# A change to a kernel

A Trainium2 kernel in raw Bass for eight cores. Each change is traced through the code before it is run; then its result is given, and at the end why.

## The inputs

From the reference program:

~~~python
kernel_name = 'mk_seq_preln_d1_jaxref_1024_432f44'
def setup_inputs(seed: int = 0):
    np.random.seed(seed)
    _w = jnp.asarray
    def _L0_attn_setup():
        import jax, jax.numpy as jnp
        import numpy as np
        B, T, D = (4, 4096, 1024)
        def _rmsnorm(y, w):
            return y * jax.lax.rsqrt(jnp.mean(y * y, axis=-1, keepdims=True) + 1e-06) * w
        key = jax.random.key(seed)
        ks = jax.random.split(key, 6)
        std = np.sqrt(2.0 / D).astype(np.float32)
        return {'x': jax.random.normal(ks[0], (B, T, D), dtype=jnp.float32), 'Wr': jax.random.normal(ks[1], (D, D), dtype=jnp.float32) * std, 'Wk': jax.random.normal(ks[2], (D, D), dtype=jnp.float32) * std, 'Wv': jax.random.normal(ks[3], (D, D), dtype=jnp.float32) * std, 'Wo': jax.random.normal(ks[4], (D, D), dtype=jnp.float32) * std, 'decay': jnp.ones((D,), dtype=jnp.float32) * 0.99, 'ln_w': jnp.ones((D,), dtype=jnp.float32)}
    _L0_attn_in = _L0_attn_setup()
    def _L0_ffn_setup():
        import jax, jax.numpy as jnp
        import numpy as np
        ALPHA = 1.0
        key = jax.random.key(seed)
        ks = jax.random.split(key, 7)
        B, S, IN, OUT = (8, 8192, 1024, 1024)
        RANK, DDIM, UDIM = (4, 100, 50)
        return {'hidden_states': jax.random.normal(ks[0], (B, S, IN), dtype=jnp.float32), 'W': jax.random.normal(ks[1], (OUT, IN), dtype=jnp.float32) * 0.02, 'b': jax.random.normal(ks[2], (OUT,), dtype=jnp.float32) * 0.02, 'lora_down': jax.random.normal(ks[3], (RANK, DDIM), dtype=jnp.float32) * 0.1, 'lora_up': jax.random.normal(ks[4], (UDIM, RANK), dtype=jnp.float32) * 0.1, 'down_aux': jax.random.normal(ks[5], (DDIM, IN), dtype=jnp.float32) * 0.03, 'up_aux': jax.random.normal(ks[6], (OUT, UDIM), dtype=jnp.float32) * 0.03}
    _L0_ffn_in = _L0_ffn_setup()
    _d = {
        "L0_attn_x": _L0_attn_in["x"],
        "L0_attn_Wr": _L0_attn_in["Wr"],
        "L0_attn_Wk": _L0_attn_in["Wk"],
        "L0_attn_Wv": _L0_attn_in["Wv"],
        "L0_attn_Wo": _L0_attn_in["Wo"],
        "L0_attn_decay": _L0_attn_in["decay"],
        "L0_attn_ln_w": _L0_attn_in["ln_w"],
        "L0_ffn_W": _L0_ffn_in["W"],
        "L0_ffn_b": _L0_ffn_in["b"],
        "L0_ffn_lora_down": _L0_ffn_in["lora_down"],
        "L0_ffn_lora_up": _L0_ffn_in["lora_up"],
        "L0_ffn_down_aux": _L0_ffn_in["down_aux"],
        "L0_ffn_up_aux": _L0_ffn_in["up_aux"],
    }
    _x0 = _d["L0_attn_x"]
    _d["L0_attn_x"] = jax.random.normal(jax.random.fold_in(jax.random.key(seed), 1), (4, 4096, 1024), dtype=_x0.dtype)
    del _x0
    return _d
~~~

## The kernel

This version passes the check below. Parts that the changes do not touch are left out, as marked.

~~~python
import numpy as np
import contextlib
import ml_dtypes
import concourse.bass as bass
import concourse.mybir as mybir
from concourse.bass_utils import run_bass_kernel_spmd
F32 = mybir.dt.float32
BF16 = mybir.dt.bfloat16
AF = mybir.ActivationFunctionType
ALU = mybir.AluOpType
B, T, D = 4, 4096, 1024
HALF = 2048
LN_CAP = 23.025850929940457
NP, NO, NG = 16, 32, 16
def build_nc():
    nc = bass.Bass("TRN2", target_bir_lowering=False)
    def dram(name, shape, kind="ExternalInput"):
        return nc.dram_tensor(name, shape, F32, kind=kind).ap()
    x_own = dram("x_own", [HALF, D])
    x_pre = dram("x_pre", [HALF, D])
    Wk_h = dram("WkT", [8, 128, D])
    Wv_h = dram("WvT", [8, 128, D])
# ... lines 23 to 31 left out
    id_h = nc.dram_tensor("ident", [128, 128], BF16, kind="ExternalInput").ap()
    out_h = dram("out", [HALF, D], kind="ExternalOutput")
    with contextlib.ExitStack() as stk:
        def sb(name, shape, dtype):
            return stk.enter_context(nc.sbuf_tensor(name, shape, dtype))
        def sem(name):
            return stk.enter_context(nc.semaphore(name))
        WK = sb("WK", [128, 8192], BF16)
        WV = sb("WV", [128, 8192], BF16)
        WR = sb("WR", [128, 8192], BF16)
        WO = sb("WO", [128, 8192], BF16)
        WF = sb("WF", [128, 8192], BF16)
# ... lines 44 to 47 left out
        XT = [sb(f"XT{k}", [128, D], F32) for k in range(3)]
        X1 = [sb(f"X1_{k}", [128, D], F32) for k in range(3)]
        XR = [sb(f"XR{k}", [128, D], F32) for k in range(2)]
        ET = [sb(f"ET{k}", [128, 1024], F32) for k in range(2)]
        KP = sb("KP", [128, 1024], F32)
        STA = [sb(f"STA{k}", [128, 512], F32) for k in range(2)]
        TH = [sb(f"TH{k}", [128, 512], F32) for k in range(2)]
        iota = sb("iota", [128, 1024], F32)
        bb = sb("bb", [128, D], F32)
        ident = sb("ident_t", [128, 128], BF16)
        junk = sb("junk", [128, 128], F32)
        warm = sb("warm", [128, 512], BF16)
        cst = sb("cst_t", [128, 24], F32)
        e8 = sb("e8", [128, 8], F32)
# ... lines 62 to 81 left out
        PS = stk.enter_context(nc.psum_tensor("PS", [128, 8 * 512], F32))
# ... lines 83 to 86 left out
        d_cst = sem("d_cst")
        d_x = [sem(f"d_x{k}") for k in range(8)]
        d_wk = [sem(f"d_wk{k}") for k in range(8)]
        d_wv = [sem(f"d_wv{k}") for k in range(8)]
        d_wr = [sem(f"d_wr{k}") for k in range(8)]
        d_wf = [sem(f"d_wf{k}") for k in range(2)]
        d_wo = [sem(f"d_wo{k}") for k in range(2)]
        d_lora = sem("d_lora")
        d_bb = sem("d_bb")
        d_id = sem("d_id")
        d_xr = [sem(f"d_xr{k}") for k in range(4)]
        d_st = [sem(f"d_st{k}") for k in range(5)]
        p_k, p_v, p_r = sem("p_k"), sem("p_v"), sem("p_r")
        p_s, p_o, p_f, p_m = sem("p_s"), sem("p_o"), sem("p_f"), sem("p_m")
        p_t, p_t2 = sem("p_t"), sem("p_t2")
        v_pro = sem("v_pro")
        v_kc = sem("v_kc")
        v_bn, v_mv, v_ve = sem("v_bn"), sem("v_mv"), sem("v_ve")
        v_bn2, v_mv2, v_ve2 = sem("v_bn2"), sem("v_mv2"), sem("v_ve2")
        v_sq = sem("v_sq")
        v_uk, v_uv = sem("v_uk"), sem("v_uv")
        v_car = sem("v_car")
        v_st, v_cc, v_y = sem("v_st"), sem("v_cc"), sem("v_y")
        v_ss, v_x1, v_oa, v_out = sem("v_ss"), sem("v_x1"), sem("v_oa"), sem("v_out")
        v_m = sem("v_m")
        a_pro = sem("a_pro")
        a_e, a_th = sem("a_e"), sem("a_th")
        a_ap, a_ev = sem("a_ap"), sem("a_ev")
        a_ap2, a_ev2 = sem("a_ap2"), sem("a_ev2")
        g_init = sem("g_init")
        g_wo = sem("g_wo")
        g_rs, g_nb, g_rs2, g_nb2 = sem("g_rs"), sem("g_nb"), sem("g_rs2"), sem("g_nb2")
        g_inv = sem("g_inv")
        g_out = sem("g_out")
        block = stk.enter_context(nc.Block())
        def bank(k, n=1):
            return PS[:, k * 512:(k + n) * 512]
        def lnT_chunk(c):
            q, r = (c // 4) % 4, c % 4
            v = lnT[:, q * 4096:(q + 1) * 4096].rearrange("p (k t) -> p k t", k=8)
            return v[:, :, r * 128:(r + 1) * 128]
        def ln2T_chunk(g):
            s = g % 2
            return ln2T[:, s * 1024:(s + 1) * 1024].rearrange("p (k t) -> p k t", k=8)
        def y_tile(b, m):
            o = (b % 2) * 4096 + m * 512
            return yT[:, o:o + 512]
        def y_chunk(g, m):
            o = ((g // 4) % 2) * 4096 + m * 512 + (g % 4) * 128
            return yT[:, o:o + 128]
        def x_tile(c):
            if c < 8:
                return (XT + X1 + XR)[c]
            return XT[(c - 8) % 3]
        def x_sem(c):
            if c < 8:
                return d_x[c], 16
            return d_x[(c - 8) % 3], 16 * ((c - 8) // 3 + 2)
        def lnc_of(c):
            return lnc[c % 4] if c < 24 else lnc[c % 2]
        def turn_bank(c):
            k = (1, 5, 3, 7)[c % 4] if c < 8 else 6 + c % 2 if c < 23 else 1
            return bank(k).bitcast(BF16)
        def turns_of(n):
            return {3: (8, 9), 4: (10,), 5: (11,), 6: (12,), 7: (13, 14), 8: (15,),
                    }.get(n, (7 + n,) if n > 8 else ())
        def own_chunk(i):
            if i == 0:
                return 23
            return 24 + i // 2 if i < 16 and i % 2 == 1 else None
        def e_own(i):
            s = i % 4
            return ET[s // 2][:, (s % 2) * 512:(s % 2 + 1) * 512]
        def kp_own(i):
            return KP[:, (i % 2) * 512:(i % 2 + 1) * 512]
        def o_bank(g):
            return 6 if g in (13, 15) else 2
        def f_bank(g):
            return {13: 2, 15: 6}.get(g, 4)
        def turn2_bank(g):
            return bank(5 if g < 12 else 1).bitcast(BF16)
        def sq_place(g):
            return bank(4 if g <= 12 else 0)[:, 0:128]
        def x1_of(g):
            return {14: XT[2], 15: KP}.get(g, X1[g % 3])
        def xr_of(g):
            return XT[g - 14] if g >= 14 else XR[g % 2]
        def xr_sem(g):
            return (d_xr[g - 12], 16) if g >= 14 else (d_xr[g % 2], 16 * (g // 2 + 1))
        def st_sem(g):
            return d_st[g - 11] if g >= 14 else d_st[g % 3]
        wf_stage = (X1[0], X1[1])
        wo_stage = (X1[2], XR[1])
        def sync_program(e):
            def x_load(c):
                src = x_pre if c < 16 else x_own
                r = c % 16
                e.dma_start(out=x_tile(c)[:], in_=src[r * 128:(r + 1) * 128, :]
                            ).then_inc(x_sem(c)[0], 16)
            def x_next(c):
                e.wait_ge(a_ap, c - 3 if c < 11 else c - 2)
                x_load(c)
            def residual(g):
                if g == 1:
                    e.wait_ge(g_wo, 8)
                elif 2 <= g < 14:
                    e.wait_ge(v_x1, g - 1)
                elif g >= 14:
                    e.wait_ge(a_ap, 32)
                e.dma_start(out=xr_of(g)[:], in_=x_own[g * 128:(g + 1) * 128, :]
                            ).then_inc(xr_sem(g)[0], 16)
            def store(g):
                if g < 11:
                    e.wait_ge(g_out, g + 1)
                else:
                    e.wait_ge(v_out, g - 10)
                e.dma_start(out=out_h[g * 128:(g + 1) * 128, :], in_=x1_of(g)[:]
                            ).then_inc(st_sem(g), 16)
            e.dma_start(out=cst[:], in_=cst_h).then_inc(d_cst, 16)
            x_load(0)
            e.dma_start(out=ident[:], in_=id_h).then_inc(d_id, 16)
            x_load(2)
            e.wait_ge(d_x[0], 16)
            x_load(4)
            e.wait_ge(d_x[2], 16)
            x_load(6)
            for c in range(8, 28):
                x_next(c)
            residual(0)
            x_next(28)
            residual(1)
            for c in range(29, 32):
                x_next(c)
            for g in range(12):
                residual(g + 2)
                if g >= 1:
                    store(g - 1)
                if g in (6, 7):
                    residual(g + 8)
            for g in range(11, 15):
                store(g)
            for j in range(2):
                cols = slice(j * 512, (j + 1) * 512)
                e.wait_ge(v_out, 5 + j)
                e.dma_start(out=out_h[15 * 128:16 * 128, cols], in_=x1_of(15)[:, cols]
                            ).then_inc(st_sem(15), 16)
            e.wait_ge(d_st[0], 16 * 5)
            e.wait_ge(d_st[1], 16 * 5)
            e.wait_ge(d_st[2], 16 * 4)
            e.wait_ge(d_st[3], 16)
            e.wait_ge(d_st[4], 32)
        def tensor_program(e):
            def block_ready(q):
                e.wait_ge(a_ev, 4 * q + 4)
            def turn(c):
                e.wait_ge(a_ap, c + 1)
                if c == 0:
                    e.wait_ge(d_id, 16)
                if 4 <= c < 8:
                    e.wait_ge(a_ev, c - 3)
                elif 8 <= c < 23:
                    e.wait_ge(v_uv, 2)
                    e.wait_ge(a_ev, c - 1)
                elif c == 23:
                    e.wait_ge(v_uk, 16)
                else:
                    e.wait_ge(a_ev, c)
                for k in range(8):
                    ins = e.transpose(turn_bank(c)[:, k * 128:(k + 1) * 128],
                                      lnc_of(c)[:, k * 128:(k + 1) * 128], ident[:])
                ins.then_inc(p_t, 1)
            def turn_second(g):
                e.wait_ge(a_ap2, g + 1)
                if g == 0:
                    e.wait_ge(v_m, 10)
                elif g < 12:
                    e.wait_ge(v_oa, g)
                else:
                    e.wait_ge(a_ev, 32)
                    e.wait_ge(a_ev2, g)
                src = lnc[2 + g % 2]
                for k in range(8):
                    ins = e.transpose(turn2_bank(g)[:, k * 128:(k + 1) * 128],
                                      src[:, k * 128:(k + 1) * 128], ident[:])
                ins.then_inc(p_t2, 1)
            def proj_half(psum, W, m, q, h):
                for kc in range(8):
                    o = (q % 4) * 4096 + kc * 512 + h * 256
                    ins = e.matmul(psum[:, h * 256:(h + 1) * 256],
                                   W[:, m * 1024 + kc * 128:m * 1024 + (kc + 1) * 128],
                                   lnT[:, o:o + 256], start=(kc == 0), stop=(kc == 7))
                return ins
            def proj(psum, W, m, q):
                for kc in range(8):
                    o = (q % 4) * 4096 + kc * 512
                    ins = e.matmul(psum, W[:, m * 1024 + kc * 128:
                                           m * 1024 + (kc + 1) * 128],
                                   lnT[:, o:o + 512], start=(kc == 0), stop=(kc == 7))
                return ins
            def k_bank(n):
                return 2 * (n % 2)
            def v_bank(n):
                return 6 if n == 1 else 4
            e.wait_ge(v_kc, 3)
            for _ in range(24):
                e.matmul(bank(0), warm[:, 0:128], warm[:], start=True, stop=True)
            turn(0)
            turn(1)
            turn(2)
            e.wait_ge(a_ev, 2)
            e.wait_ge(d_wk[0], 16)
            proj_half(bank(0), WK, 0, 0, 0)
            e.wait_ge(d_wv[0], 16)
            proj_half(bank(4), WV, 0, 0, 0)
            turn(3)
            turn(4)
            e.wait_ge(a_ev, 4)
            proj_half(bank(0), WK, 0, 0, 1)
            proj_half(bank(4), WV, 0, 0, 1)
            turn(5)
            e.wait_ge(d_wk[1], 16)
            proj(bank(2), WK, 1, 0)
            turn(6)
            e.wait_ge(d_wv[1], 16)
            proj(bank(6), WV, 1, 0)
            turn(7)
            e.wait_ge(a_ev, 6)
            proj_half(bank(1), WK, 0, 1, 0)
            proj_half(bank(5), WV, 0, 1, 0)
            e.wait_ge(a_ev, 8)
            proj_half(bank(1), WK, 0, 1, 1).then_inc(p_k, 1)
            proj_half(bank(5), WV, 0, 1, 1).then_inc(p_v, 1)
            proj(bank(3), WK, 1, 1).then_inc(p_k, 1)
            proj(bank(7), WV, 1, 1).then_inc(p_v, 1)
            for n in range(2, NP):
                blk, m = n // 8, n % 8
                if n < 8:
                    e.wait_ge(d_wk[m], 16)
                if n == 8:
                    block_ready(2)
                e.wait_ge(v_uk, n - 1)
                proj(bank(k_bank(n)), WK, m, 2 * blk)
                if n == 8:
                    for c in turns_of(n):
                        turn(c)
                    e.wait_ge(v_uv, n)
                    proj(bank(v_bank(n)), WV, m, 2 * blk)
                    block_ready(3)
                proj(bank(k_bank(n) + 1), WK, m, 2 * blk + 1).then_inc(p_k, 1)
                if n < 8:
                    e.wait_ge(d_wv[m], 16)
                if n != 8:
                    for c in turns_of(n):
                        turn(c)
                    e.wait_ge(v_uv, 1 if n == 2 else n)
                    proj(bank(v_bank(n)), WV, m, 2 * blk)
                proj(bank(v_bank(n) + 1), WV, m, 2 * blk + 1).then_inc(p_v, 1)
            def low_rank(k):
                pair = 2 if k % 2 == 0 else 4
                if k == 0:
                    e.wait_ge(v_uk, 16)
                    e.wait_ge(d_lora, 64)
                elif k == 1:
                    e.wait_ge(v_uv, 16)
                    e.wait_ge(v_m, 1)
                elif k == 2:
# ... lines 353 to 355 left out
                for j in range(2):
                    cols = slice(j * 512, (j + 1) * 512)
                    if k == 0:
                        ins = e.matmul(bank(pair + j)[0:4, :], ldT[:], da[:, cols],
                                       start=True, stop=True)
                    elif k == 1:
                        ins = e.matmul(bank(pair + j)[0:50, :], luT[:], m1[:, cols],
                                       start=True, stop=True)
                    else:
                        kc = k - 2
                        ins = e.matmul(bank(pair + j),
                                       m2[:, kc * 128:(kc + 1) * 128],
                                       uaT[:, cols], start=True, stop=True)
                ins.then_inc(p_m, 1)
            def squares(g):
# ... lines 371 to 382 left out
            def out_proj(g):
# ... lines 384 to 386 left out
                elif g == 13:
                    e.wait_ge(v_uv, 16 + NO)
                elif g >= 14:
                    e.wait_ge(v_x1, g - 1)
# ... lines 391 to 411 left out
                def product(m, j):
                    return e.matmul(bank(o + j), ln2T_chunk(g)[:, m, :],
                                    WF[:, m * 1024 + j * 512:m * 1024 + (j + 1) * 512],
                                    start=(m == 0), stop=(m == 7))
                if g < 15:
                    for m in range(8):
                        product(m, 0)
                        ins = product(m, 1)
                    ins.then_inc(p_f, 1)
                else:
                    for j in range(2):
                        for m in range(8):
                            ins = product(m, j)
                        ins.then_inc(p_f, 1)
            for i in range(NO):
                b, m = i // 8, i % 8
                if m == 0:
                    block_ready(4 + b)
                e.wait_ge(v_uk, 16 + i)
                if i == 0:
                    e.wait_ge(a_ev, 23)
                proj(bank(6), WK, m, 4 + b).then_inc(p_k, 1)
                if i >= 1:
                    e.wait_ge(v_uv, 16 + i)
                proj(bank(7), WV, m, 4 + b).then_inc(p_v, 1)
                if own_chunk(i) is not None and i not in (9, 11, 13):
                    turn(own_chunk(i))
                if i == 9:
                    low_rank(9)
                if b == 0:
                    e.wait_ge(d_wr[m], 16)
                if i >= 1:
                    e.wait_ge(a_th, i)
                proj(bank(0), WR, m, 4 + b).then_inc(p_r, 1)
                if i in (9, 11, 13):
                    turn(own_chunk(i))
                if i < 9:
                    low_rank(i)
                if b >= 1 and m % 2 == 1:
                    g = (b - 1) * 4 + m // 2
# ... lines 452 to 475 left out
        def vector_program(e):
            def stats(c):
                s, n = x_sem(c)
                e.wait_ge(s, n)
                o = (c % 4) * 12
                x = x_tile(c)
                if c >= 4:
                    e.wait_ge(v_mv, c - 3)
                e.bn_stats(bn[:, o:o + 6], x[:, 0:512]).then_inc(v_bn, 1)
                e.bn_stats(bn[:, o + 6:o + 12], x[:, 512:1024]).then_inc(v_bn, 1)
                e.wait_ge(v_bn, 2 * c + 2)
                e.bn_aggr(mv[:, 2 * c:2 * c + 2], bn[:, o:o + 12]).then_inc(v_mv, 1)
                e.wait_ge(v_mv, c + 1)
                e.tensor_scalar_add(ve[:, c:c + 1], mv[:, 2 * c + 1:2 * c + 2], 1e-5
                                    ).then_inc(v_ve, 1)
            e.memset(kc_[:, 0:1], LN_CAP).then_inc(v_kc, 1)
            e.memset(kc_[:, 2:3], -0.5).then_inc(v_kc, 1)
            e.memset(warm[:], 0.0).then_inc(v_kc, 1)
            for c in range(5):
                stats(c)
            e.wait_ge(a_pro, 1)
            e.tensor_scalar_add(e8[:], e8[:], 1.0).then_inc(v_pro, 1)
            e.wait_ge(v_pro, 1)
            e.reciprocal(dec[:], e8[:]).then_inc(v_pro, 1)
            e.wait_ge(v_pro, 2)
            e.tensor_scalar_max(dec[:], dec[:], 1e-7).then_inc(v_pro, 1)
            for b in range(4):
                e.tensor_scalar_add(tb[:, b:b + 1], cst[:, 17:18], 512.0 * b
                                    ).then_inc(v_pro, 1)
            for c in range(5, 8):
                stats(c)
            e.wait_ge(a_pro, 2)
            e.tensor_scalar_mul(nld[:], lnd[:], -1.0).then_inc(v_pro, 1)
            e.tensor_scalar_mul(bpre[:, 0:8], lnd[:], 2047.0).then_inc(v_pro, 1)
            e.tensor_scalar_mul(bpre[:, 8:16], lnd[:], 1023.0).then_inc(v_pro, 1)
            e.wait_ge(v_pro, 10)
            for b in range(4):
                e.tensor_scalar(bown[:, 8 * b:8 * b + 8], lnd[:], tb[:, b:b + 1],
                                LN_CAP, ALU.mult, ALU.add).then_inc(v_pro, 1)
            for n in range(NP):
                m = n % 8
                e.wait_ge(p_k, n + 1)
                e.wait_ge(a_e, n + 1)
                if n == 0:
                    e.wait_ge(a_pro, 3)
                if n >= 1:
                    e.wait_ge(v_uv, n)
                e.scalar_tensor_tensor(KP[:], ET[n % 2][:], cE[:, m:m + 1],
                                       bank(2 * (n % 2), 2), ALU.min, ALU.mult
                                       ).then_inc(v_uk, 1)
                stats(8 + n)
                e.wait_ge(p_v, n + 1)
                e.wait_ge(v_uk, n + 1)
                e.scalar_tensor_tensor(KP[:], KP[:], 1.0, bank(6 if n == 1 else 4, 2),
                                       ALU.mult, ALU.mult,
                                       accum_out=acc[:, n:n + 1]).then_inc(v_uv, 1)
            e.wait_ge(v_uv, 16)
            e.tensor_add(carry[:], acc[:, 0:8], acc[:, 8:16]).then_inc(v_car, 1)
            e.wait_ge(v_car, 1)
# ... lines 535 to 549 left out
            def gate(i):
                b, m = i // 8, i % 8
                e.wait_ge(a_th, i + 1)
                e.wait_ge(v_st, i + 1)
                if b >= 2:
                    e.wait_ge(p_o, 4 * (b - 1))
                e.scalar_tensor_tensor(y_tile(b, m), TH[i % 2][:], 1.0,
                                       STA[i % 2][:], ALU.add, ALU.mult
                                       ).then_inc(v_y, 1)
                e.tensor_copy(carry[:, m:m + 1], STA[i % 2][:, 511:512]
                              ).then_inc(v_cc, 1)
            def sum_squares(g):
                e.wait_ge(p_s, g + 1)
                if g == 0:
                    e.wait_ge(d_id, 16)
                e.scalar_tensor_tensor(
                    junk[:], sq_place(g), 1.0,
                    ident[:], ALU.mult, ALU.mult,
                    accum_out=ssq[:, g:g + 1]).then_inc(v_ss, 1)
                e.wait_ge(v_ss, g + 1)
                e.tensor_scalar(sqe[:, g:g + 1], ssq[:, g:g + 1], 1.0 / 1024.0, 4e-6,
                                ALU.mult, ALU.add).then_inc(v_sq, 1)
            def residual(g):
                e.wait_ge(p_o, g + 1)
                e.wait_ge(g_inv, g + 1)
                s, n = xr_sem(g)
                e.wait_ge(s, n)
                if 3 <= g < 14:
                    e.wait_ge(d_st[g % 3], 16 * (g // 3))
                x1 = x1_of(g)
                e.scalar_tensor_tensor(x1[:], bank(o_bank(g), 2), inv[:, g:g + 1],
                                       xr_of(g)[:], ALU.mult, ALU.add
                                       ).then_inc(v_x1, 1)
                o = (g % 4) * 12
                e.wait_ge(v_x1, g + 1)
                e.bn_stats(bn[:, o:o + 6], x1[:, 0:512]).then_inc(v_bn2, 1)
                e.bn_stats(bn[:, o + 6:o + 12], x1[:, 512:1024]).then_inc(v_bn2, 1)
                e.wait_ge(v_bn2, 2 * g + 2)
                e.bn_aggr(mv[:, 64 + 2 * g:66 + 2 * g], bn[:, o:o + 12]
                          ).then_inc(v_mv2, 1)
                e.wait_ge(v_mv2, g + 1)
                e.tensor_scalar_add(ve[:, 32 + g:33 + g], mv[:, 65 + 2 * g:66 + 2 * g],
                                    1e-5).then_inc(v_ve2, 1)
            def finish(g):
                x1 = x1_of(g)
                e.wait_ge(p_f, g + 1)
                e.wait_ge(a_ap2, g + 1)
                e.tensor_tensor(x1[:], x1[:], bank(f_bank(g), 2), ALU.add
                                ).then_inc(v_oa, 1)
                if g < 11:
                    return
                e.wait_ge(v_oa, g + 1 if g < 14 else 16)
                e.tensor_tensor(x1[:], x1[:], bb[:], ALU.add).then_inc(v_out, 1)
            def finish_last():
                x1 = x1_of(15)
                e.wait_ge(a_ap2, 16)
                e.tensor_tensor(x1[:], x1[:], bb[:], ALU.add).then_inc(v_oa, 1)
                finish(14)
                for j in range(2):
                    cols = slice(j * 512, (j + 1) * 512)
                    e.wait_ge(p_f, 16 + j)
                    e.tensor_tensor(x1[:, cols], x1[:, cols], bank(f_bank(15) + j),
                                    ALU.add).then_inc(v_out, 1)
            done = 0
            for i in range(NO):
                b, m = i // 8, i % 8
                e.wait_ge(p_k, 16 + i + 1)
                e.wait_ge(a_e, 16 + i + 1)
                e.scalar_tensor_tensor(kp_own(i), e_own(i), 1.0, bank(6),
                                       ALU.min, ALU.mult).then_inc(v_uk, 1)
                if b <= 1 and m % 2 == 0:
                    stats(24 + i // 2)
                if i > done:
                    gate(done)
                    done += 1
                e.wait_ge(p_v, 16 + i + 1)
                e.wait_ge(v_uk, 16 + i + 1)
                e.tensor_tensor(kp_own(i), kp_own(i), bank(7), ALU.mult
                                ).then_inc(v_uv, 1)
                e.wait_ge(v_uv, 16 + i + 1)
                if b == 0:
                    e.wait_ge(v_car, 2)
# ... lines 632 to 641 left out
                    sum_squares(g)
                    gate(done)
                    done += 1
                    residual(g)
                    if g >= 1:
                        finish(g - 1)
            sum_squares(12)
            residual(12)
            sum_squares(13)
            residual(13)
            finish(11)
            sum_squares(14)
            residual(14)
            sum_squares(15)
            residual(15)
            finish(12)
            finish(13)
            finish_last()
        def scalar_program(e):
            def x_load(c):
                e.dma_start(out=x_tile(c)[:], in_=x_pre[c * 128:(c + 1) * 128, :]
                            ).then_inc(x_sem(c)[0], 16)
            def staging_free(c):
                if c >= 4:
                    e.wait_ge(p_t, c - 3 if c < 26 else c - 1)
            def normalise(c):
                e.wait_ge(g_nb, c + 1)
                staging_free(c)
                e.activation(out=lnc_of(c)[:], in_=x_tile(c)[:], func=AF.Identity,
                             bias=nb[:, c:c + 1], scale=rs[:, c:c + 1]
                             ).then_inc(a_ap, 1)
            def evacuate(c):
                e.wait_ge(p_t, c + 1)
                if c >= 16:
                    e.wait_ge(p_v, 8 if c < 24 else 16)
                e.activation(out=lnT_chunk(c),
                             in_=turn_bank(c).rearrange("p (k t) -> p k t", k=8),
                             func=AF.Copy).then_inc(a_ev, 1)
            def decay_prefix(n):
                blk, m = n // 8, n % 8
                if n >= 2:
                    e.wait_ge(v_uk, n - 1)
                e.activation(out=ET[n % 2][:], in_=iota[:], func=AF.Exp,
                             scale=nld[:, m:m + 1],
                             bias=bpre[:, n:n + 1]).then_inc(a_e, 1)
            def decay_own(i):
                m = i % 8
                if i < 4:
                    e.wait_ge(v_uk, 15 + i // 2)
                else:
                    e.wait_ge(v_uk, 16 + i - 3)
                e.activation(out=e_own(i), in_=iota[:, 0:512], func=AF.Exp,
                             scale=lnd[:, m:m + 1],
                             bias=bown[:, i:i + 1]).then_inc(a_e, 1)
            def tanh(i):
                e.wait_ge(p_r, i + 1)
                if i >= 2:
                    e.wait_ge(v_y, i - 1)
                e.activation(out=TH[i % 2][:], in_=bank(0), func=AF.Tanh, scale=0.5
                             ).then_inc(a_th, 1)
            def normalise_second(g):
                e.wait_ge(g_nb2, g + 1)
                if g < 2:
                    e.wait_ge(p_t, 23 + g)
                else:
                    e.wait_ge(p_t2, g - 1)
                k = 32 + g
                e.activation(out=lnc[2 + g % 2][:], in_=x1_of(g)[:],
                             func=AF.Identity, bias=nb[:, k:k + 1],
                             scale=rs[:, k:k + 1]).then_inc(a_ap2, 1)
            def evacuate_second(g):
                e.wait_ge(p_t2, g + 1)
                if g >= 2:
                    e.wait_ge(p_f, g - 1)
                e.activation(out=ln2T_chunk(g),
                             in_=turn2_bank(g).rearrange("p (k t) -> p k t", k=8),
                             func=AF.Copy).then_inc(a_ev2, 1)
            x_load(1)
            x_load(3)
            e.wait_ge(v_kc, 1)
            e.activation(out=kc_[:, 1:2], in_=kc_[:, 0:1], func=AF.Exp
                         )
            e.wait_ge(d_x[1], 16)
            x_load(5)
            normalise(0)
            for c in range(1, 8):
                normalise(c)
                if c == 1:
                    x_load(7)
                evacuate(c - 1)
                if c == 2:
                    e.wait_ge(d_cst, 16)
                    e.activation(out=e8[:], in_=cst[:, 0:8], func=AF.Exp, scale=-1.0
                                 ).then_inc(a_pro, 1)
                if c == 5:
                    e.wait_ge(v_pro, 3)
                    e.activation(out=lnd[:], in_=dec[:], func=AF.Ln
                                 ).then_inc(a_pro, 1)
                    e.wait_ge(a_pro, 2)
                    e.activation(out=cE[:], in_=lnd[:], func=AF.Exp, scale=2047.0,
                                 bias=kc_[:, 0:1]).then_inc(a_pro, 1)
            evacuate(7)
            e.wait_ge(g_init, 1)
            e.wait_ge(v_pro, 10)
            decay_prefix(0)
            decay_prefix(1)
            for n in range(NP):
                for c in turns_of(n):
                    evacuate(c)
                if n + 2 < NP:
                    decay_prefix(n + 2)
                normalise(8 + n)
            e.wait_ge(v_pro, 14)
            decay_own(0)
            decay_own(1)
            for i in range(NO):
                b, m = i // 8, i % 8
                if own_chunk(i) is not None and i not in (9, 11, 13):
                    evacuate(own_chunk(i))
                tanh(i)
                if i in (9, 11, 13):
                    evacuate(own_chunk(i))
                if m % 2 == 1 and i >= 11:
                    evacuate_second((b - 1) * 4 + m // 2 - 1)
# ... lines 766 to 781 left out
        def gpsimd_program(e):
            def rsqrt_first(c):
                e.wait_ge(v_ve, c + 1)
                if c == 0:
                    e.wait_ge(v_kc, 2)
                e.tensor_tensor(rs[:, c:c + 1], ve[:, c:c + 1], kc_[:, 2:3], ALU.pow
                                ).then_inc(g_rs, 1)
                e.wait_ge(g_rs, c + 1)
                e.tensor_scalar(nb[:, c:c + 1], mv[:, 2 * c:2 * c + 1],
                                rs[:, c:c + 1], -1.0, ALU.mult, ALU.mult
                                ).then_inc(g_nb, 1)
            def rsqrt_gate(g):
                e.wait_ge(v_sq, g + 1)
                e.tensor_tensor(inv[:, g:g + 1], sqe[:, g:g + 1], kc_[:, 2:3], ALU.pow
                                ).then_inc(g_inv, 1)
            def bias(g):
                e.wait_ge(v_oa, g + 1)
                if g == 0:
                    e.wait_ge(d_bb, 16)
                x1 = x1_of(g)
                e.tensor_tensor(x1[:], x1[:], bb[:], ALU.add).then_inc(g_out, 1)
            def rsqrt_second(g):
                c = 32 + g
                e.wait_ge(v_ve2, g + 1)
                e.tensor_tensor(rs[:, c:c + 1], ve[:, c:c + 1], kc_[:, 2:3], ALU.pow
                                ).then_inc(g_rs2, 1)
                e.wait_ge(g_rs2, g + 1)
                e.tensor_scalar(nb[:, c:c + 1], mv[:, 2 * c:2 * c + 1],
                                rs[:, c:c + 1], -1.0, ALU.mult, ALU.mult
                                ).then_inc(g_nb2, 1)
            def weights(dst, src, m, s):
                e.dma_start(out=dst[:, m * 1024:(m + 1) * 1024], in_=src[m]
                            ).then_inc(s[m], 16)
            e.wait_ge(d_x[0], 16)
            weights(WK, Wk_h, 0, d_wk)
            weights(WV, Wv_h, 0, d_wv)
            rsqrt_first(0)
            weights(WK, Wk_h, 1, d_wk)
            rsqrt_first(1)
            weights(WV, Wv_h, 1, d_wv)
            rsqrt_first(2)
            e.iota(iota[:], pattern=[[1, 1024]], base=0, channel_multiplier=0,
                   allow_small_or_imprecise_dtypes=True).then_inc(g_init, 1)
            for m in range(2, 7):
                rsqrt_first(m + 1)
                weights(WK, Wk_h, m, d_wk)
                weights(WV, Wv_h, m, d_wv)
            weights(WK, Wk_h, 7, d_wk)
            weights(WV, Wv_h, 7, d_wv)
            def wf_load(kc):
                if kc >= 2:
                    e.wait_ge(v_m, 2 + kc - 1)
                e.dma_start(out=wf_stage[kc % 2][:], in_=Wf_h[kc]
                            ).then_inc(d_wf[kc % 2], 16)
            def wo_load(kc):
                if kc >= 2:
                    e.wait_ge(g_wo, kc - 1)
                e.dma_start(out=wo_stage[kc % 2][:], in_=Wo_h[kc]
                            ).then_inc(d_wo[kc % 2], 16)
            e.dma_start(out=ldT[:], in_=ldT_h).then_inc(d_lora, 16)
            e.dma_start(out=luT[:], in_=luT_h).then_inc(d_lora, 16)
            e.dma_start(out=da, in_=da_h).then_inc(d_lora, 16)
            e.dma_start(out=uaT[:], in_=uaT_h).then_inc(d_lora, 16)
            e.wait_ge(a_ap, 8)
            for c in range(8, 24):
                rsqrt_first(c)
                if 14 <= c < 22:
                    weights(WR, Wr_h, c - 14, d_wr)
                if 15 <= c < 23:
                    wo_load(c - 15)
# ... lines 852 to 861 left out
            e.dma_start(out=bb[:], in_=b_h.broadcast_to((128, D))).then_inc(d_bb, 16)
            rsqrt_first(24)
            rsqrt_first(25)
            wf_load(2)
            wf_load(3)
            rsqrt_first(26)
            wf_load(4)
            wf_load(5)
            rsqrt_first(27)
            wf_load(6)
            wf_load(7)
            rsqrt_first(28)
            for g in range(16):
                rsqrt_gate(g)
# ... lines 876 to 878 left out
                if g < 3:
                    rsqrt_first(29 + g)
        block.sync(sync_program)
        block.tensor(tensor_program)
# ... lines 883 to 887 left out
def kernel(**inputs):
    global _nc_cache
    def arr(name):
        return np.ascontiguousarray(np.asarray(inputs[name], dtype=np.float32))
    def by_feature(w):
        return np.ascontiguousarray(
            w.reshape(8, 128, 8, 128).transpose(0, 3, 2, 1).reshape(8, 128, D))
    def by_row(w):
        return np.ascontiguousarray(w.T.reshape(8, 128, D))
    x = arr("L0_attn_x")
    shared = {
# ... lines 899 to 907 left out
        "uaT": np.ascontiguousarray(arr("L0_ffn_up_aux").T),
        "ident": np.eye(128, dtype=ml_dtypes.bfloat16),
    }
    decay8 = arr("L0_attn_decay").reshape(8, 128).T
# ... lines 912 to 916 left out
    for cid in range(8):
# ... lines 918 to 923 left out
        in_maps.append(dict(
            shared, cst=cst,
            x_own=np.ascontiguousarray(x[b, h * HALF:(h + 1) * HALF]),
            x_pre=np.ascontiguousarray(x[b, 0:HALF])))
    res = run_bass_kernel_spmd(nc, in_maps, core_ids=list(range(8)))
    out = np.empty((B, T, D), np.float32)
# ... lines 930 to 934 left out
~~~

## The check

Each version is built for the chip and then run in the instruction-level simulator with its race detector on. The run must end, and the outputs must be finite and agree with the reference within bounds. A version can fail by a data race, a semaphore race, a deadlock, NaN or inf, wrong values, a read of memory that it has not written, or a refusal by the build. The simulator fills memory that was never written with NaN and refuses most reads of bytes that still belong to an earlier tile. The race detector takes semaphore waits and drains, with what follows from them, as order. Queue order serves between TensorE's matmuls and transposes, except in the row-tile case below; on another engine it does not order a compute instruction's write after an earlier compute instruction's read, whatever the distance. It also counts as data races, when nothing orders them, two engines on one PSUM bank and 32-partition quadrant, reads included; two matmuls from different row tiles of one tiling mode into one bank and quadrant; and two Pool instructions in which different Q7 cores both read or both write the same 16 partitions, the cores being counted from each operand's start partition. A wait on an engine's compute instruction covers its earlier compute instructions. Most reads of SBUF or PSUM bytes last written under another tensor's name are refused, padding included.

## Change 1, to the kernel above

~~~diff
--- before.py
+++ after.py
@@ -104,7 +104,7 @@
         v_bn, v_mv, v_ve = sem("v_bn"), sem("v_mv"), sem("v_ve")
         v_bn2, v_mv2, v_ve2 = sem("v_bn2"), sem("v_mv2"), sem("v_ve2")
         v_sq = sem("v_sq")
-        v_uk, v_uv = sem("v_uk"), sem("v_uv")
+        v_uk, v_uv, v_ev = sem("v_uk"), sem("v_uv"), sem("v_ev")
         v_car = sem("v_car")
         v_st, v_cc, v_y = sem("v_st"), sem("v_cc"), sem("v_y")
         v_ss, v_x1, v_oa, v_out = sem("v_ss"), sem("v_x1"), sem("v_oa"), sem("v_out")
@@ -140,8 +140,9 @@
             return XT[(c - 8) % 3]
         def x_sem(c):
             if c < 8:
-                return d_x[c], 16
-            return d_x[(c - 8) % 3], 16 * ((c - 8) // 3 + 2)
+                return d_x[c], 32 if c < 2 else 16
+            k = (c - 8) % 3
+            return d_x[k], 16 * ((c - 8) // 3 + (3 if k < 2 else 2))
         def lnc_of(c):
             return lnc[c % 4] if c < 24 else lnc[c % 2]
         def turn_bank(c):
@@ -150,6 +151,11 @@
         def turns_of(n):
             return {3: (8, 9), 4: (10,), 5: (11,), 6: (12,), 7: (13, 14), 8: (15,),
                     }.get(n, (7 + n,) if n > 8 else ())
+        def wait_turned(e, c):
+            if c in (6, 7):
+                e.wait_ge(v_ev, c - 5)
+            else:
+                e.wait_ge(a_ev, c + 1 if c < 6 else c - 1)
         def own_chunk(i):
             if i == 0:
                 return 23
@@ -184,7 +190,7 @@
                 e.dma_start(out=x_tile(c)[:], in_=src[r * 128:(r + 1) * 128, :]
                             ).then_inc(x_sem(c)[0], 16)
             def x_next(c):
-                e.wait_ge(a_ap, c - 3 if c < 11 else c - 2)
+                e.wait_ge(a_ap, 7 if c < 11 else c - 2)
                 x_load(c)
             def residual(g):
                 if g == 1:
@@ -202,14 +208,23 @@
                     e.wait_ge(v_out, g - 10)
                 e.dma_start(out=out_h[g * 128:(g + 1) * 128, :], in_=x1_of(g)[:]
                             ).then_inc(st_sem(g), 16)
+            for c in range(2):
+                e.dma_start(out=x_tile(c)[0:64], in_=x_pre[c * 128:c * 128 + 64, :]
+                            ).then_inc(x_sem(c)[0], 16)
+            e.dma_start(out=ident[:], in_=id_h).then_inc(d_id, 16)
             e.dma_start(out=cst[:], in_=cst_h).then_inc(d_cst, 16)
-            x_load(0)
-            e.dma_start(out=ident[:], in_=id_h).then_inc(d_id, 16)
+            e.wait_ge(d_x[1], 32)
             x_load(2)
-            e.wait_ge(d_x[0], 16)
+            e.wait_ge(d_wk[0], 16)
+            x_load(3)
+            e.wait_ge(d_x[3], 16)
             x_load(4)
-            e.wait_ge(d_x[2], 16)
+            e.wait_ge(d_wk[1], 16)
+            x_load(5)
+            e.wait_ge(d_x[4], 16)
             x_load(6)
+            e.wait_ge(d_x[5], 16)
+            x_load(7)
             for c in range(8, 28):
                 x_next(c)
             residual(0)
@@ -237,20 +252,20 @@
             e.wait_ge(d_st[4], 32)
         def tensor_program(e):
             def block_ready(q):
-                e.wait_ge(a_ev, 4 * q + 4)
+                wait_turned(e, 4 * q + 3)
             def turn(c):
                 e.wait_ge(a_ap, c + 1)
                 if c == 0:
                     e.wait_ge(d_id, 16)
                 if 4 <= c < 8:
-                    e.wait_ge(a_ev, c - 3)
+                    wait_turned(e, c - 4)
                 elif 8 <= c < 23:
                     e.wait_ge(v_uv, 2)
-                    e.wait_ge(a_ev, c - 1)
+                    wait_turned(e, c - 2)
                 elif c == 23:
                     e.wait_ge(v_uk, 16)
                 else:
-                    e.wait_ge(a_ev, c)
+                    wait_turned(e, c - 1)
                 for k in range(8):
                     ins = e.transpose(turn_bank(c)[:, k * 128:(k + 1) * 128],
                                       lnc_of(c)[:, k * 128:(k + 1) * 128], ident[:])
@@ -262,7 +277,7 @@
                 elif g < 12:
                     e.wait_ge(v_oa, g)
                 else:
-                    e.wait_ge(a_ev, 32)
+                    wait_turned(e, 31)
                     e.wait_ge(a_ev2, g)
                 src = lnc[2 + g % 2]
                 for k in range(8):
@@ -287,37 +302,45 @@
                 return 2 * (n % 2)
             def v_bank(n):
                 return 6 if n == 1 else 4
+            def zeros(count):
+                for _ in range(count):
+                    e.matmul(bank(6), warm[:, 0:128], warm[:], start=True, stop=True)
+            def quarter(m, q, h):
+                e.wait_ge(d_wk[m], 16)
+                ins_k = proj_half(bank(2 * m + q), WK, m, q, h)
+                e.wait_ge(d_wv[m], 16)
+                ins_v = proj_half(bank(4 + 2 * m + q), WV, m, q, h)
+                return ins_k, ins_v
             e.wait_ge(v_kc, 3)
-            for _ in range(24):
-                e.matmul(bank(0), warm[:, 0:128], warm[:], start=True, stop=True)
+            zeros(28)
             turn(0)
+            zeros(5)
             turn(1)
+            zeros(5)
+            e.wait_ge(a_ev, 2)
+            quarter(0, 0, 0)
             turn(2)
-            e.wait_ge(a_ev, 2)
-            e.wait_ge(d_wk[0], 16)
-            proj_half(bank(0), WK, 0, 0, 0)
-            e.wait_ge(d_wv[0], 16)
-            proj_half(bank(4), WV, 0, 0, 0)
             turn(3)
-            turn(4)
             e.wait_ge(a_ev, 4)
-            proj_half(bank(0), WK, 0, 0, 1)
-            proj_half(bank(4), WV, 0, 0, 1)
-            turn(5)
+            quarter(0, 0, 1)
             e.wait_ge(d_wk[1], 16)
             proj(bank(2), WK, 1, 0)
-            turn(6)
+            turn(4)
             e.wait_ge(d_wv[1], 16)
             proj(bank(6), WV, 1, 0)
+            turn(5)
+            turn(6)
+            e.wait_ge(a_ev, 6)
+            quarter(0, 1, 0)
             turn(7)
-            e.wait_ge(a_ev, 6)
-            proj_half(bank(1), WK, 0, 1, 0)
-            proj_half(bank(5), WV, 0, 1, 0)
-            e.wait_ge(a_ev, 8)
-            proj_half(bank(1), WK, 0, 1, 1).then_inc(p_k, 1)
-            proj_half(bank(5), WV, 0, 1, 1).then_inc(p_v, 1)
-            proj(bank(3), WK, 1, 1).then_inc(p_k, 1)
-            proj(bank(7), WV, 1, 1).then_inc(p_v, 1)
+            quarter(1, 1, 0)
+            wait_turned(e, 7)
+            ins_k, ins_v = quarter(0, 1, 1)
+            ins_k.then_inc(p_k, 1)
+            ins_v.then_inc(p_v, 1)
+            ins_k, ins_v = quarter(1, 1, 1)
+            ins_k.then_inc(p_k, 1)
+            ins_v.then_inc(p_v, 1)
             for n in range(2, NP):
                 blk, m = n // 8, n % 8
                 if n < 8:
@@ -429,7 +452,7 @@
                     block_ready(4 + b)
                 e.wait_ge(v_uk, 16 + i)
                 if i == 0:
-                    e.wait_ge(a_ev, 23)
+                    wait_turned(e, 22)
                 proj(bank(6), WK, m, 4 + b).then_inc(p_k, 1)
                 if i >= 1:
                     e.wait_ge(v_uv, 16 + i)
@@ -504,6 +527,11 @@
                                     ).then_inc(v_pro, 1)
             for c in range(5, 8):
                 stats(c)
+            for c in (6, 7):
+                e.wait_ge(p_t, c + 1)
+                e.tensor_copy(lnT_chunk(c),
+                              turn_bank(c).rearrange("p (k t) -> p k t", k=8)
+                              ).then_inc(v_ev, 1)
             e.wait_ge(a_pro, 2)
             e.tensor_scalar_mul(nld[:], lnd[:], -1.0).then_inc(v_pro, 1)
             e.tensor_scalar_mul(bpre[:, 0:8], lnd[:], 2047.0).then_inc(v_pro, 1)
@@ -658,9 +686,6 @@
             finish(13)
             finish_last()
         def scalar_program(e):
-            def x_load(c):
-                e.dma_start(out=x_tile(c)[:], in_=x_pre[c * 128:(c + 1) * 128, :]
-                            ).then_inc(x_sem(c)[0], 16)
             def staging_free(c):
                 if c >= 4:
                     e.wait_ge(p_t, c - 3 if c < 26 else c - 1)
@@ -716,31 +741,29 @@
                 e.activation(out=ln2T_chunk(g),
                              in_=turn2_bank(g).rearrange("p (k t) -> p k t", k=8),
                              func=AF.Copy).then_inc(a_ev2, 1)
-            x_load(1)
-            x_load(3)
+            for c in range(2):
+                e.dma_start(out=x_tile(c)[64:128],
+                            in_=x_pre[c * 128 + 64:c * 128 + 128, :]
+                            ).then_inc(x_sem(c)[0], 16)
             e.wait_ge(v_kc, 1)
             e.activation(out=kc_[:, 1:2], in_=kc_[:, 0:1], func=AF.Exp
                          )
-            e.wait_ge(d_x[1], 16)
-            x_load(5)
             normalise(0)
             for c in range(1, 8):
                 normalise(c)
-                if c == 1:
-                    x_load(7)
-                evacuate(c - 1)
+                if c < 7:
+                    evacuate(c - 1)
                 if c == 2:
                     e.wait_ge(d_cst, 16)
                     e.activation(out=e8[:], in_=cst[:, 0:8], func=AF.Exp, scale=-1.0
                                  ).then_inc(a_pro, 1)
-                if c == 5:
+                if c == 7:
                     e.wait_ge(v_pro, 3)
                     e.activation(out=lnd[:], in_=dec[:], func=AF.Ln
                                  ).then_inc(a_pro, 1)
                     e.wait_ge(a_pro, 2)
                     e.activation(out=cE[:], in_=lnd[:], func=AF.Exp, scale=2047.0,
                                  bias=kc_[:, 0:1]).then_inc(a_pro, 1)
-            evacuate(7)
             e.wait_ge(g_init, 1)
             e.wait_ge(v_pro, 10)
             decay_prefix(0)
@@ -812,22 +835,25 @@
             def weights(dst, src, m, s):
                 e.dma_start(out=dst[:, m * 1024:(m + 1) * 1024], in_=src[m]
                             ).then_inc(s[m], 16)
-            e.wait_ge(d_x[0], 16)
+            e.wait_ge(d_x[0], 32)
             weights(WK, Wk_h, 0, d_wk)
             weights(WV, Wv_h, 0, d_wv)
             rsqrt_first(0)
-            weights(WK, Wk_h, 1, d_wk)
             rsqrt_first(1)
-            weights(WV, Wv_h, 1, d_wv)
-            rsqrt_first(2)
             e.iota(iota[:], pattern=[[1, 1024]], base=0, channel_multiplier=0,
                    allow_small_or_imprecise_dtypes=True).then_inc(g_init, 1)
-            for m in range(2, 7):
-                rsqrt_first(m + 1)
+            e.wait_ge(d_x[2], 16)
+            weights(WK, Wk_h, 1, d_wk)
+            weights(WV, Wv_h, 1, d_wv)
+            for c in range(2, 7):
+                rsqrt_first(c)
+            e.wait_ge(d_x[6], 16)
+            weights(WK, Wk_h, 2, d_wk)
+            weights(WV, Wv_h, 2, d_wv)
+            rsqrt_first(7)
+            for m in range(3, 8):
                 weights(WK, Wk_h, m, d_wk)
                 weights(WV, Wv_h, m, d_wv)
-            weights(WK, Wk_h, 7, d_wk)
-            weights(WV, Wv_h, 7, d_wv)
             def wf_load(kc):
                 if kc >= 2:
                     e.wait_ge(v_m, 2 + kc - 1)
~~~

### Trace

1. The diff in order.
 - New semaphore `v_ev`.
 - `x_sem`: d_x[0] and d_x[1] now reach 32 for chunks 0 and 1; later counts shift.
 - `wait_turned`: chunks 6 and 7 on v_ev, the others on a_ev.
 - `x_next`: a_ap threshold 7 for c < 11.
 - sync: chunks 0 and 1 load as half tiles, chunks 2 to 7 load here, paced by d_x and d_wk.
 - tensor: waits renamed through `wait_turned`; warm-up moves to bank 6; `quarter` added; first pairs reordered over banks 0 to 7.
 - vector: two `tensor_copy` evacuations of chunks 6 and 7 from PSUM into lnT.
 - scalar: lower halves of chunks 0 and 1; evacuate(6) and evacuate(7) removed; Ln and cE moved to c == 7.
 - gpsimd: weight loads repaced, iota moved.

2. Input semaphores. For c = 0, sync sends partitions 0 to 63 and scalar sends 64 to 127, each with `.then_inc(x_sem(c)[0], 16)`, so d_x[0] reaches 32. The waits ask for 32: `stats(0)`, and `e.wait_ge(d_x[0], 32)` on gpsimd. Could a partial sum from both DMAs satisfy a wait? Only the full 32 does, and the Trainium skill (DMA page) says only the full count means that the data landed. Chunk 8 gives k = 0, 16*(0+3) = 48; chunk 9 gives 48; chunk 10 gives k = 2, 32; chunk 31 gives k = 2, 16*(7+2) = 144, which is d_x[2]'s own 16 plus eight loads. Counts agree.

3. Can chunk 8's load overtake a wait or a reader of XT[0]? It waits for a_ap >= 7. normalise(0) follows g_nb 1, which follows v_ve 1, hence stats(0). The gpsimd wait on d_x[0] precedes rsqrt_first(0). Its d_x[2] wait precedes rsqrt_first(2), so normalise(2). At a_ap 7 all of these are past. Chunk 11 waits for a_ap 9, the reader of chunk 8. Closed.

4. Start-up cycles. sync waits for d_x[1] = 32, which needs only scalar's unconditional half. Then d_wk[0] comes from gpsimd after d_x[0]. Then x3, d_x[3], x4, and d_wk[1]: gpsimd needs v_ve 2 and d_x[2], both already supplied. Then x5, x6 after d_x[4], x7 after d_x[5]. Vector does stats(0..4) and waits for a_pro 1, set at c == 2 after evacuate(1), which needs turn(1). turn(1) needs a_ap 2 and follows zeros and turn(0), nothing later. gpsimd's d_x[6] wait needs nothing from gpsimd beyond d_wk[1]. No cycle.

5. Late start-up. Vector now waits for p_t 7 and 8 before a_pro 2. turn(7) needs a_ap 8, and normalise(7) stands before Ln on scalar; Ln needs v_pro 3, given earlier. normalise(7) needs p_t 4 and g_nb 8, the latter from stats(7), which precedes the copies. The chain ends; no deadlock.

6. Evacuation counts. Scalar evacuates 0 to 5, giving a_ev 1 to 6, then chunk 8 gives 7: `c - 1` = 7. Chunk 22 gives 21, chunk 31 gives 30. block_ready(1) is not called; block_ready(2) asks chunk 11, a_ev 10. turn(8) asks chunk 6, v_ev 1; turn(9) asks chunk 7, v_ev 2. These match. Some a_ev lines may sit in parts left out of tensor_program's helpers; nothing is assumed of them.

7. The new copies as instructions: one PSUM input read as bf16, an SBUF output `lnT_chunk(c)`, legal for the Vector engine. Chunk 6 goes to lnT quarter 1, columns 256 to 383 of each kc group; no earlier reader of that place exists at the start.

8. PSUM banks in the first pairs. `turn_bank` for c < 8 is (1, 5, 3, 7)[c % 4]: chunks 4, 5, 6, 7 use banks 1, 5, 3, 7. `quarter(m, q, h)` writes `bank(2 * m + q)` and `bank(4 + 2 * m + q)`.
 - Warm-up: bank 6, later overwritten by PE itself in proj(bank(6)).
 - quarter(0,0,h): banks 0 and 4, no turn there.
 - turn(4) into bank 1 waits for a_ev 1, turn(5) into bank 5 for a_ev 2, turn(6) into bank 3 for a_ev 3, turn(7) into bank 7 for a_ev 4. Each covers the previous occupant.
 - quarter(0,1,0): banks 1 and 5, after `e.wait_ge(a_ev, 6)`, so chunks 4 and 5 are out.

9. The next call is `quarter(1, 1, 0)`, directly after `turn(7)` and before `wait_turned(e, 7)`. Its banks are 2*1+1 = 3 and 4+2+1 = 7. Bank 3 holds turn(6)'s 1024 bf16 columns, the whole 2 KiB, and bank 7 holds turn(7)'s. Are both evacuated by then? The readers are vector's copies, with `e.wait_ge(p_t, c + 1)` and v_ev 1 and 2.

10. Among what PE has waited for by that point: a_ap 8, a_ev 6 and, inside quarter, d_wk[1] and d_wv[1], both already met. No v_ev wait has been made. a_ap 8 passes through g_nb 8 to stats(7), which covers vector up to stats(7); the copies come after it in the vector program, so it does not cover them. For bank 7, the copy becomes ready at p_t 8, raised by turn(7)'s last transpose, while PE runs straight on to the matmuls into banks 3 and 7. The left operands, lnT chunks 4 and 5, are safe under a_ev 6, but the outputs are not.

11. Does anything else order them? `wait_turned(e, 7)` stands after quarter(1,1,0), so it guards only quarter(0,1,1) and quarter(1,1,1). proj_half with h = 0 writes fp32 columns 0 to 255, the same first 1024 bytes per partition that the copy reads as transposes 0 to 3. So it is both a bank conflict on all quadrants and an overlap of bytes. The Trainium skill's PSUM page says that a TensorE write and a VectorE read on one bank and quadrant raise a collision unless a semaphore separates them. The finding: a data race on banks 3 and 7, present in every schedule.

12. Remaining places. quarter(0,1,1) uses banks 1 and 5 after v_ev 2. p_k and p_v increments stay two each before n = 2. The WK and WV buffers are written once per slice, each waited by d_wk or d_wv. The iota still signals g_init before decay_prefix. No further fault.

13. Forecast: the unordered access of step 10 is met during the first eight chunks, before any output exists. Overwritten transposes would also spoil values, but the race detector meets the unordered PSUM pair first. A data race is expected.

Verdict before the run: it fails with a data race (chance of passing: 3 in 100).

### Result

The version failed with a data race.

~~~text
PsumBankConflict: PSUM bank conflict (core 0): PE WRITE(PS) and the earlier DVE READ(PS) both use PSUM bank 3, partitions 0-31, and nothing orders them: the earlier instruction is DVE instruction #43 and engine PE is only synchronized with DVE instructions through #42.
Prior Instruction I-3058 : DVE TensorCopy out=[dt.bfloat16@lnT_set+4352:[[16384, 128], [512, 8], [1, 128]]] in=[dt.bfloat16@PS_set+3072:[[8192, 128], [1, 1024]]]  update:S[v_ev]++1
Current Instruction I-378 :  PE Matmult out=[dt.float32@PS_set+1536:[[4096, 128], [1, 256]]] in=[dt.bfloat16@lnT_set+4096:[[16384, 128], [1, 256]], dt.bfloat16@WK_set+1024:[[8192, 128], [1, 128]]] start_tensor_calc=True stop_tensor_calc=False tile_size=(128, 128) tile_position=(0, 0) 
~~~

## Trying a fix

Steps 9 to 11 found this: DVE #43, the TensorCopy of chunk 6 raising `v_ev`, reads PSUM bank 3, while PE, synchronized through DVE #42, writes it in `quarter(1, 1, 0)`. Bank 7 has the same fault, so the fix puts `v_ev` 2 before both writes.

~~~diff
--- before.py
+++ after.py
@@ -334,6 +334,6 @@
             quarter(0, 1, 0)
             turn(7)
+            wait_turned(e, 7)
             quarter(1, 1, 0)
-            wait_turned(e, 7)
             ins_k, ins_v = quarter(0, 1, 1)
             ins_k.then_inc(p_k, 1)
~~~

With `v_ev` at 2, both vector copies are complete before PE writes banks 3 and 7, and the later quarters keep the same cover. The earlier wait adds no cycle: the copies need only `turn(6)`, `turn(7)` and the statistics through chunk 7, none of which needs `quarter(1, 1, 0)`. No count changes. What remains is a second fault hidden behind this one, in the shifted input counts or the left-out lines, which seems unlikely. Chance of passing: 91 in 100.

The patched version passed the check.

The run confirms that `wait_turned(e, 7)` before `quarter(1, 1, 0)` cures the fault in both banks, though it was not run on a chip. The bank 3 matmuls need only `v_ev` 1; the bank 7 matmuls need 2. So the one wait also holds the bank 3 matmuls behind the copy of chunk 7, which the rule does not ask. No run tests the bank 7 conflict alone. The forecast's possible second fault did not appear.

## Why change 1 failed

The rule that decides is that a TensorE write and a VectorE read of one PSUM bank and quadrant need an order between them. It stands in the check's text and on the Trainium skill's PSUM page. Before the change, `e.wait_ge(a_ev, 8)` stood before the bank 3 and bank 7 projections. By that page a chip would be harmed when the two overlap: `PSUM_COLLISION` and wrong data.

The trace in hindsight. The forecast was right. Step 10 decided it: "No v_ev wait has been made", and `a_ap` 8 "covers vector up to stats(7)". By count, 3 memsets, 32 instructions for eight `stats` calls and 7 others make 42 DVE instructions before the copy of chunk 6.

One word in step 10 is false: lnT is not the left operand, since `proj_half` passes the weights as `lhsT` and lnT third, as `rhs`. The finding does not rest on it.

The bank 7 conflict named in steps 10 and 11 was not reported, since the check stopped at bank 3. The patched version waits for `v_ev` 2 before both banks.

To carry over. When a PSUM evacuation moves to another engine and signals a new semaphore, check for each later TensorE write into that bank and quadrant, matmul or transpose, that a wait covering the new reader stands before it in TensorE's program.
